# A change to a kernel

A Trainium2 kernel in raw Bass. Each change is traced through the code before it is run; then its result is given, and at the end why.

## The inputs

The reference program's inputs, by name, type and shape:

~~~text
x: float32 [8192, 16]
src: int32 [262144]
dst: int32 [262144]
edge_attr_9: float32 [262144, 9]
edge_type_8: int32 [262144]
L0_gnn_weights: int32 [3]
L0_gnn_W1: float32 [25, 64]
L0_gnn_b1: float32 [64]
L0_gnn_W2: float32 [64, 64]
L0_gnn_b2: float32 [64]
L0_gnn_W3: float32 [80, 32]
L0_gnn_b3: float32 [32]
L0_gnn_W4: float32 [32, 10]
L0_gnn_b4: float32 [10]
L1_gnn_W1: float32 [16, 64]
L1_gnn_b1: float32 [64]
L1_gnn_W2: float32 [64, 64]
L1_gnn_b2: float32 [64]
L1_gnn_W3: float32 [64, 16]
L1_gnn_b3: float32 [16]
L2_gnn_W1: float32 [8, 16, 32]
L2_gnn_root1: float32 [16, 32]
L2_gnn_b1: float32 [32]
L2_gnn_W2: float32 [8, 32, 16]
L2_gnn_root2: float32 [32, 16]
L2_gnn_b2: float32 [16]
L3_gnn_W1: float32 [64, 32]
L3_gnn_b1: float32 [64]
L3_gnn_W2: float32 [16, 64]
L3_gnn_b2: float32 [16]
~~~

## The kernel

This version passes the check below. Parts that the changes do not touch are left out, as marked.

~~~python
import concourse.bass as bass
from concourse import mybir
from contextlib import ExitStack
import numpy as np
def gnn_stack_kernel(
    nc, x, src, dst, edge_attr, edge_type, L0_weights, L0_W1, L0_b1, L0_W2, L0_b2, L0_W3, L0_b3, L0_W4, L0_b4,
    L1_W1, L1_b1, L1_W2, L1_b2, L1_W3, L1_b3, L2_W1, L2_root1, L2_b1, L2_W2, L2_root2, L2_b2,
    L3_W1T, L3_b1, L3_W2T, L3_b2, out,
):
    fp32, bf16, fp16, i32 = mybir.dt.float32, mybir.dt.bfloat16, mybir.dt.float16, mybir.dt.int32
    ALU = mybir.AluOpType
    ACT = mybir.ActivationFunctionType
    AX = mybir.AxisListType.X
    P = 128
    N, D = x.shape
# ... lines 16 to 18 left out
    R, _, D2 = L2_W1.shape
    DA = edge_attr.shape[1]
    H = L0_W1.shape[1]
# ... lines 22 to 25 left out
    J = 64
    NC = EP // J
    SUB = 16
# ... lines 29 to 34 left out
    t_table = dram("t_table", (N, D))
# ... lines 36 to 77 left out
        def sem(self, name):
            s = self.enter_context(nc.semaphore(f"{self.tag}_{name}"))
            self.sems.append(s)
            return s
# ... lines 82 to 91 left out
        def __init__(self, eng, sem, base=0):
# ... lines 93 to 101 left out
    with ctx:
# ... lines 103 to 118 left out
        def setup():
            with Phase("su") as ph:
# ... lines 121 to 182 left out
                def _(sp):
# ... lines 184 to 193 left out
                    sp.dma_start(t_table, x).then_inc(s_x, 16)
# ... lines 195 to 207 left out
                def _(act):
# ... lines 209 to 218 left out
                    with act.Fori(0, EP // (2 * U)) as i:
                        for b in range(2):
                            act.wait_ge(s_oh, i * (8 * U) + 4 * U * b + 1)
                            act.wait_ge(s_idx, 2)
                            for k, t in enumerate((hiD, loD, hiS2, loS2)):
                                act.copy(keys[:, b, k, :], t[:, bass.ds(i * (2 * U) + b * U, U)]).then_inc(s_key, 1)
# ... lines 225 to 241 left out
                def _(v):
# ... lines 243 to 277 left out
                    ch(v.reduce_sum(col[:, 0:1], eq0[:, :], axis=AX))
# ... lines 279 to 307 left out
                    ch.link(v.reduce_sum(cntd[:, :], cnt8[:, :, :], axis=AX))
# ... lines 309 to 353 left out
        def collect(tag, S, F, carry, G, is_max=False):
            with Phase(tag) as ph:
# ... lines 356 to 366 left out
                s_g = ph.sem("gathered")
# ... lines 368 to 394 left out
                def _(g):
                    g.indirect_dma_start(out=row[:, :], out_offset=None, in_=S,
                                         in_offset=bass.IndirectOffsetOnAxis(ap=fixE[:, 0:1], axis=0)).then_inc(s_row, 16)
                    g.wait_ge(s_v, 6)
                    g.indirect_dma_start(out=S, out_offset=bass.IndirectOffsetOnAxis(ap=fixE[:, 0:1], axis=0),
                                         in_=row[:, :], in_offset=None).then_inc(s_fix, 16)
                    g.wait_ge(s_fix, 16)
                    for t in range(NT):
                        g.indirect_dma_start(out=G[:, t, :], out_offset=None, in_=S,
                                             in_offset=bass.IndirectOffsetOnAxis(ap=lastE[:, t:t + 1], axis=0)).then_inc(s_g, 16)
                    g.wait_ge(s_g, 16 * NT)
            ph.close_block()
        def windows(KP, KT, VK):
            with Phase("wn") as ph:
# ... lines 409 to 431 left out
                def _(sp):
                    sp.dma_start(rec_rows, bass.AP(rec_d.tensor, WIN, [[ROW, E // ROW], [1, WIN]])).then_inc(s_rows, 16)
# ... lines 434 to 436 left out
                def _(g):
                    g.iota(nid[:, :], pattern=[[1, NT]], base=0, channel_multiplier=NT).then_inc(s_id, 1)
                    g.wait_ge(s_rows, 16)
                    for t in range(NT):
                        g.indirect_dma_start(out=WI[:, t, :], out_offset=None, in_=rec_rows,
                                             in_offset=bass.IndirectOffsetOnAxis(ap=startR[:, t:t + 1], axis=0)).then_inc(s_w, 16)
# ... lines 443 to 496 left out
        def adjacency(KP, KT):
            with Phase("ad") as ph:
# ... lines 499 to 519 left out
                def _(v):
# ... lines 521 to 525 left out
                    with v.Fori(0, NBLK // 2) as i:
                        for b in range(2):
                            for k in range(NBT):
                                m = b * NBT + k
                                cols = bass.ds(i * (2 * CB) + m * TB, TB)
# ... lines 531 to 562 left out
                def _(sp):
                    with sp.Fori(0, NBLK // 2) as i:
                        for b in range(2):
                            sp.wait_ge(s_ev, i * (4 * NBT) + (b + 1) * (CB // EV) + 4)
                            sp.dma_start(adj[bass.ds(i * 2 + b, 1), :, :].rearrange("a p w -> (a p) w"),
# ... lines 568 to 571 left out
        def spmm(tag, X, F, VK, AG):
            with Phase(tag) as ph:
# ... lines 574 to 607 left out
                def _(sp):
                    def load(blk, k, h):
                        sp.dma_start(AB[:, k, :], adj[bass.ds(blk, 1), :, h * HT * CB:(h + 1) * HT * CB].rearrange("a p w -> (a p) w")).then_inc(s_a[k], 16)
# ... lines 611 to 623 left out
                def _(v):
# ... lines 625 to 642 left out
                    with v.Fori(0, NO // 2) as i:
                        for b in range(2):
# ... lines 645 to 648 left out
                            ov = OV[:, bass.ds(s * 2, 2), :, :, :]
# ... lines 650 to 657 left out
                    def places(c, b):
                        v.tensor_copy(VKs[:, b, :], VKb[:, bass.ds(c, 1), :].rearrange("p a g -> p (a g)")).then_inc(s_k, 1)
# ... lines 660 to 662 left out
                    def rows_out(c, b):
                        v.wait_ge(s_y, c + NO + 3)
                        v.tensor_copy(AG[:, bass.ds(c * 2, 2), :].rearrange("p t f -> p (t f)"), psY[b][:, 0:2 * F]).then_inc(s_yo, 1)
# ... lines 666 to 737 left out
        def sum_pass(tag, table, F, idxv, S, carry, weight=None):
            with Phase(tag) as ph:
                ix = ph.sb("ix", [P, 2, J], i32)
                G = ph.sb("G", [P, 2, J, F])
                kp = ph.ps("kp", [P, 2, J])
                wt = ph.ps("wt", [P, 2, J])
                s_ix = [ph.sem(f"index{b}") for b in range(2)]
                s_g = [ph.sem(f"gathered{b}") for b in range(2)]
                s_st = [ph.sem(f"stored{b}") for b in range(2)]
                s_free = ph.sem("slots_free")
                s_scan = ph.sem("scanned")
                s_v = ph.sem("vector")
                s_turn = ph.sem("turn")
                block = ph.enter_context(nc.Block())
                K = 4 if weight is not None else 2
                rows = edge_rows(S)
                @block.sync
                def _(sp):
                    sp.sem_inc(s_free, 2)
                    for b in range(2):
                        sp.dma_start(ix[:, b, :], idxv[:, b * J:(b + 1) * J]).then_inc(s_ix[b], 16)
                    def store(i, b):
                        sp.wait_ge(s_v, i * (2 * K) + K * (b + 1) + 1)
                        sp.dma_start(rows[:, bass.ds(i * (2 * J * F) + b * J * F, J * F)],
                                     G[:, b, :, :].rearrange("p j f -> p (j f)")).then_inc(s_st[b], 16)
                    with sp.Fori(0, NC // 2 - 1) as i:
                        for b in range(2):
                            store(i, b)
                            sp.wait_ge(s_st[b], i * 16 + 16)
                            sp.sem_inc(s_free, 1)
                            sp.dma_start(ix[:, b, :], idxv[:, bass.ds(i * (2 * J) + (2 + b) * J, J)]).then_inc(s_ix[b], 16)
                    for b in range(2):
                        c = NC - 2 + b
                        sp.wait_ge(s_v, K * (c + 1) + 1)
                        sp.dma_start(rows[:, c * J * F:(c + 1) * J * F],
                                     G[:, b, :, :].rearrange("p j f -> p (j f)")).then_inc(s_st[b], 16)
                    for b in range(2):
                        sp.wait_ge(s_st[b], 16 * (NC // 2))
                @block.gpsimd
                def _(g):
                    with g.Fori(0, NC // 2) as i:
                        for b in range(2):
                            g.wait_ge(s_ix[b], i * 16 + 16)
                            g.wait_ge(s_free, i * 2 + b + 1)
                            g.sem_inc(s_turn, 1)
                            for j in range(J):
                                g.indirect_dma_start(out=G[:, b, j, :], out_offset=None, in_=table,
                                                     in_offset=bass.IndirectOffsetOnAxis(ap=ix[:, b, j:j + 1], axis=0)).then_inc(s_g[b], 16)
                @block.vector
                def _(v):
                    v.memset(carry[:, :], 0.0).then_inc(s_v, 1)
                    with v.Fori(0, NC // 2) as i:
                        for b in range(2):
                            ch = Chain(v, s_v, i * (2 * K) + K * b + 1)
                            ch.wait()
                            ch(v.tensor_scalar(kp[:, b, :], keep[:, bass.ds(i * (2 * J) + b * J, J)], 1.0, None, ALU.mult))
                            if weight is not None:
                                ch(v.tensor_scalar(wt[:, b, :], weight[:, bass.ds(i * (2 * J) + b * J, J)], 1.0, None, ALU.mult))
                            v.wait_ge(s_g[b], i * (16 * J) + 16 * J)
                            ch.wait()
                            if weight is not None:
                                ch.link(v.tensor_tensor(G[:, b, :, :], G[:, b, :, :],
                                                        wt[:, b, :].unsqueeze(2).broadcast_to([P, J, F]), ALU.mult))
                            for f in range(F):
                                ins = v.tensor_tensor_scan(G[:, b, :, f], kp[:, b, :], G[:, b, :, f], carry[:, f:f + 1],
                                                           ALU.mult, ALU.add)
                            ins.then_inc(s_scan, 1)
                            v.wait_ge(s_scan, i * 2 + b + 1)
                            ch(v.tensor_copy(carry[:, :], G[:, b, J - 1, :]))
                            assert ch.n == K
            ph.close_block()
        def message_pass(tag, W1b, W2b, carry):
            with Phase(tag) as ph:
                ix = ph.sb("ix", [P, 2, J], i32)
                ea = ph.sb("ea", [P, 2, J * DA])
                G = ph.sb("G", [P, 2, J, 32])
                M = ph.sb("M", [P, 2, J, H])
                pen = ph.ps("pen", [P, 2, J])
                XT = ph.sb("XT", [P, 2, 512])
                HT = ph.sb("HT", [P, 2, 512])
                psT = ph.ps("psT", [P, 512])
                psH = [ph.ps(f"psH{b}", [P, 512]) for b in range(2)]
                psM = [ph.ps(f"psM{b}", [P, 1024]) for b in range(2)]
                s_ix = [ph.sem(f"index{b}") for b in range(2)]
                s_ea = [ph.sem(f"attr{b}") for b in range(2)]
                s_g = [[ph.sem(f"gathered{b}{s}") for s in range(J // SUB)] for b in range(2)]
                s_st = [ph.sem(f"stored{b}") for b in range(2)]
                s_row = ph.sem("rows_complete")
                s_t = ph.sem("transposed")
                s_xt = ph.sem("xt")
                s_m1 = ph.sem("hidden")
                s_h = ph.sem("relu")
                s_m2 = ph.sem("messages")
                s_ev = ph.sem("messages_out")
                s_scan = ph.sem("scanned")
                s_v = ph.sem("vector")
                s_turn = ph.sem("turn")
                block = ph.enter_context(nc.Block())
                NS = J // SUB
                rows = edge_rows(S64)
                @block.sync
                def _(sp):
                    for b in range(2):
                        sp.sem_inc(s_st[b], 16)
                    def load_index(b, cols):
                        sp.dma_start(ix[:, b, :], srcv[:, cols]).then_inc(s_ix[b], 16)
                    def load_attr(b, acols):
                        sp.dma_start(ea[:, b, :], attrv[:, acols]).then_inc(s_ea[b], 16)
                    for b in range(2):
                        load_index(b, slice(b * J, (b + 1) * J))
                        load_attr(b, slice(b * J * DA, (b + 1) * J * DA))
                    with sp.Fori(0, NC // 2 - 1) as i:
                        for b in range(2):
                            for s in range(NS):
                                sp.wait_ge(s_g[b][s], i * (16 * SUB) + 16 * SUB)
                            load_index(b, bass.ds(i * (2 * J) + (2 + b) * J, J))
                            sp.wait_ge(s_row, i * 2 + b + 5)
                            load_attr(b, bass.ds(i * (2 * J * DA) + (2 + b) * J * DA, J * DA))
                            sp.wait_ge(s_v, i * 4 + 2 * b + 3)
                            sp.dma_start(rows[:, bass.ds(i * (2 * J * H) + b * J * H, J * H)],
                                         M[:, b, :, :].rearrange("p j f -> p (j f)")).then_inc(s_st[b], 16)
                    for b in range(2):
                        c = NC - 2 + b
                        sp.wait_ge(s_v, 2 * (c + 1) + 1)
                        sp.dma_start(rows[:, c * J * H:(c + 1) * J * H],
                                     M[:, b, :, :].rearrange("p j f -> p (j f)")).then_inc(s_st[b], 16)
                    for b in range(2):
                        sp.wait_ge(s_st[b], 16 * (NC // 2) + 16)
                @block.gpsimd
                def _(g):
                    for b in range(2):
                        g.memset(G[:, b, :, :], 0.0).then_inc(s_row, 1)
                    g.wait_ge(s_row, 2)
                    for b in range(2):
                        g.memset(G[:, b, :, D + DA:D + DA + 1], 1.0).then_inc(s_row, 1)
                    g.wait_ge(s_row, 4)
                    with g.Fori(0, NC // 2) as i:
                        for b in range(2):
# ... lines 876 to 885 stand in the diff
                    act.wait_ge(s_row, 4)
                    with act.Fori(0, NC // 2) as i:
                        for b in range(2):
                            act.wait_ge(s_ea[b], i * 16 + 16)
                            act.wait_ge(s_t, i * (2 * NS) + NS * (b + 1))
                            act.copy(G[:, b, :, D:D + DA], ea[:, b, :].rearrange("p (j f) -> p j f", f=DA)).then_inc(s_row, 1)
                            for s in range(NS):
                                n = b * NS + s
                                act.wait_ge(s_t, i * (2 * NS) + n + 1 + 2 * NS)
                                act.copy(XT[:, s % 2, :], psT[:, :]).then_inc(s_xt, 1)
                                act.wait_ge(s_m1, i * (2 * NS) + n + 1)
                                act.wait_ge(s_m2, i * (2 * NS) + n + 1)
                                act.activation(HT[:, 0, :], psH[0][:, :], ACT.Relu).then_inc(s_h, 1)
                                act.activation(HT[:, 1, :], psH[1][:, :], ACT.Relu).then_inc(s_h, 1)
                                act.wait_ge(s_m2, i * (2 * NS) + n + 2)
                                if s == 0:
                                    act.wait_ge(s_st[b], i * 16 + 16)
                                act.copy(M[:, b, s * SUB:(s + 1) * SUB, :].rearrange("p j f -> p (j f)"),
                                         psM[s % 2][:, :]).then_inc(s_ev, 1)
                @block.tensor
                def _(pe):
                    pe.sem_inc(s_t, 2 * NS)
                    pe.sem_inc(s_m2, 1)
                    with pe.Fori(0, NC // 2) as i:
                        for b in range(2):
                            pe.wait_ge(s_row, i * 2 + b + 5)
                            for s in range(NS):
                                n = b * NS + s
                                pe.wait_ge(s_g[b][s], i * (16 * SUB) + 16 * SUB)
                                for q in range(4):
                                    o = s * SUB + 4 * q
                                    ins = pe.transpose(psT[:, q * P:(q + 1) * P],
                                                       G[:, b, o:o + 4, :].rearrange("p j f -> p (j f)"), ident[:, :])
                                ins.then_inc(s_t, 1)
                                pe.wait_ge(s_xt, i * (2 * NS) + n + 1)
                                pe.wait_ge(s_h, i * (4 * NS) + 2 * n + 1)
                                for h in range(2):
                                    ins = pe.matmul(psH[h][:, :], W1b[64 * h:64 * h + 64, :], XT[64 * h:64 * h + 64, s % 2, :],
                                                    start=True, stop=True)
                                ins.then_inc(s_m1, 1)
                                pe.wait_ge(s_h, i * (4 * NS) + 2 * n + 3)
                                for q in range(4):
                                    for h in range(2):
                                        o = (4 * q + 2 * h) * H
                                        ins = pe.matmul(psM[s % 2][:, o:o + 2 * H], HT[:, h, q * P:(q + 1) * P], W2b[:, :],
                                                        start=True, stop=True)
                                ins.then_inc(s_m2, 1)
                @block.vector
                def _(v):
                    v.memset(carry[:, :], -BIG).then_inc(s_v, 1)
                    with v.Fori(0, NC // 2) as i:
                        for b in range(2):
                            ch = Chain(v, s_v, i * 4 + 2 * b + 1)
                            ch.wait()
                            ch(v.tensor_scalar(pen[:, b, :], keep[:, bass.ds(i * (2 * J) + b * J, J)], -1.0, BIG, ALU.add, ALU.mult))
                            v.wait_ge(s_ev, i * (2 * NS) + NS * (b + 1))
                            ch.wait()
                            for f in range(H):
                                ins = v.tensor_tensor_scan(M[:, b, :, f], pen[:, b, :], M[:, b, :, f], carry[:, f:f + 1],
                                                           ALU.add, ALU.max)
                            ins.then_inc(s_scan, 1)
                            v.wait_ge(s_scan, i * 2 + b + 1)
                            ch(v.tensor_copy(carry[:, :], M[:, b, J - 1, :]))
            ph.close_block()
        def node_mlp(tag, X, Fi, Y, Fo, W2, W1=None, b1=None, Hd=None):
            with Phase(tag) as ph:
                NG = NT // GP
                Hd = Hd if W1 is not None else Fi
                bank = 512 if Fo > P else Fo
                xs = ph.sb("xs", [P, 2, GP, Fi])
                xt = ph.sb("xt", [Fi, 2, GP * P])
                ht = ph.sb("ht", [Hd, 2, GP * P])
                psX = ph.ps("psX", [Fi, GP * P])
                psH = ph.ps("psH", [Hd, GP * P])
                psY = ph.ps("psY", [P, GP, bank])
                s_x = ph.sem("staged")
                s_t = ph.sem("transposed")
                s_xt = ph.sem("xt")
                s_h = ph.sem("hidden")
                s_ht = ph.sem("relu")
                s_y = ph.sem("products")
                s_yo = ph.sem("out")
                s_turn = ph.sem("turn")
                s_turn2 = ph.sem("turn_out")
                block = ph.enter_context(nc.Block())
                src_t = ht if W1 is not None else xt
                @block.vector
                def _(v):
                    with v.Fori(0, NG // 2) as i:
                        for b in range(2):
                            v.tensor_scalar(xs[:, b, :, :], X[:, bass.ds(i * (2 * GP) + b * GP, GP), :], 1.0, None,
                                            ALU.mult).then_inc(s_x, 1)
                            v.wait_ge(s_t, i * 2 + b + 1)
                            v.wait_ge(s_y, i * 2 + b + 1)
                            if W1 is None and b1 is not None:
                                v.tensor_scalar(xt[:, b, :], psX[:, :], b1, 0.0, ALU.add, ALU.max).then_inc(s_xt, 1)
                            else:
                                v.tensor_copy(xt[:, b, :], psX[:, :]).then_inc(s_xt, 1)
                @block.scalar
                def _(act):
                    act.sem_inc(s_yo, 1)
                    with act.Fori(0, NG // 2) as i:
                        for b in range(2):
                            if W1 is not None:
                                act.wait_ge(s_h, i * 2 + b + 1)
                                act.activation(ht[:, b, :], psH[:, :], ACT.Relu, bias=b1).then_inc(s_ht, 1)
                            act.wait_ge(s_y, i * 2 + b + 2)
                            act.sem_inc(s_turn2, 1)
                            act.copy(Y[:, bass.ds(i * (2 * GP) + b * GP, GP), :], psY[:, :, 0:Fo]).then_inc(s_yo, 1)
                @block.tensor
                def _(pe):
                    pe.sem_inc(s_y, 1)
                    with pe.Fori(0, NG // 2) as i:
                        for b in range(2):
                            pe.wait_ge(s_x, i * 2 + b + 1)
                            pe.sem_inc(s_turn, 1)
# ... lines 1002 to 1057 left out
        def norm_residual(v, ch, root, Z, m, var, sq):
            ch.link(v.tensor_tensor(Z, Z, xR[:, :, :], ALU.add))
            ch.link(v.reduce_sum(m, Z, axis=AX))
# ... lines 1061 to 1063 left out
            ch.link(v.reduce_sum(var, sq, axis=AX))
# ... lines 1065 to 1071 left out
        with ExitStack() as c:
# ... lines 1073 to 1107 left out
            with nc.Fori(0, LAYERS) as layer:
                message_pass("mp", W1b, W2b, carry)
                with ExitStack() as cc:
                    G = sb(cc, "Gn0", [P, NT, H])
# ... lines 1112 to 1118 left out
                    collect("mc", S64, H, carry, G, is_max=True)
                    def aggregate(v, ch, root, ph):
                        ch(v.tensor_copy(X80[:, :, 0:D], xN[:, :, :]))
                        ch.link(v.tensor_tensor(G[:, :, :], G[:, :, :], over_t(b2n[:, :], H), ALU.add))
                        ch.link(v.scalar_tensor_tensor(X80[:, :, D:D + H], G[:, :, :], 0.0, over_f(has[:, :], H), ALU.max, ALU.mult))
                    steps("ma", aggregate)
                    node_mlp("mn", X80, D + H, Y, C4, W4s[:, :], W1=W3s[:, :], b1=b3s[:, 0:1], Hd=H3)
                    def select(v, ch, root, ph):
                        ch(v.tensor_copy(wl[:, :], wmask[:, bass.ds(layer, 1)]))
# ... lines 1128 to 1130 left out
                        ch.link(v.reduce_sum(ss[:, :], sq[:, :, :].rearrange("p (g u) f -> p g (u f)", u=USERS), axis=AX))
# ... lines 1132 to 1141 left out
                    steps("ms", select, stores=[(node_rows(t_table), flat(xN))])
# ... lines 1143 to 1195 left out
        def spread(tag, X, buf, table, first, F):
            with Phase(tag) as ph:
# ... lines 1198 to 1201 left out
                def _(g):
                    for t in range(NT):
                        g.indirect_dma_start(out=buf, out_offset=bass.IndirectOffsetOnAxis(ap=firstE[:, t:t + 1], axis=0),
                                             in_=X[:, t, :], in_offset=None).then_inc(s_s, 16)
                    g.indirect_dma_start(out=first[:, :], out_offset=None, in_=table,
                                         in_offset=bass.IndirectOffsetOnAxis(ap=dst0[:, 0:1], axis=0)).then_inc(s_f, 16)
# ... lines 1208 to 1210 left out
        def edge_weights():
            with ExitStack() as c:
# ... lines 1213 to 1215 left out
                with Phase("ew") as ph:
# ... lines 1217 to 1232 left out
                    def _(sp):
# ... lines 1234 to 1238 left out
                        with sp.Fori(0, NC // 2 - 1) as i:
                            for b in range(2):
                                sp.wait_ge(s_v, i * (2 * K) + K * (b + 1) + 1)
                                load(b, bass.ds(i * (2 * J * R) + (2 + b) * J * R, J * R), bass.ds(i * (2 * J) + (2 + b) * J, J))
                    @block.vector
                    def _(v):
                        v.wait_ge(s_c, 1)
                        v.sem_inc(s_v, 1)
                        with v.Fori(0, NC // 2) as i:
                            for b in range(2):
                                ch = Chain(v, s_v, i * (2 * K) + K * b + 1)
                                ch.wait()
                                cols = bass.ds(i * (2 * J) + b * J, J)
# ... lines 1252 to 1263 left out
                                ch(v.reduce_sum(wE[:, cols], oh[:, :, :], axis=AX))
# ... lines 1265 to 1317 left out
        def sheaf_pass(tag, first, W1q, W2q, b1c, b2n, carry, acc):
            with Phase(tag) as ph:
                C = 2 * D
                ix = ph.sb("ix", [P, 2, J], i32)
                G = ph.sb("G", [P, 2, J, D + 1])
# ... lines 1323 to 1347 left out
                psV = ph.ps("psV", [P, SUB * C])
# ... lines 1349 to 1352 left out
                s_g = [ph.sem(f"gathered{b}") for b in range(2)]
# ... lines 1354 to 1369 left out
                s_turn = ph.sem("turn")
                s_acc = ph.sem("sums")
                block = ph.enter_context(nc.Block())
                NS = J // SUB
# ... lines 1374 to 1383 left out
                def _(sp):
                    def load_index(b, c):
                        sp.dma_start(ix[:, b, :], srcv[:, bass.ds(c * J, J)]).then_inc(s_ix[b], 16)
                    def load_rows(b, c):
                        sp.dma_start(E1[:, b, :, :].rearrange("p j f -> p (j f)"), xrows[:, bass.ds(c * (J * F1), J * F1)]).then_inc(s_e1[b], 16)
                    def load_keys(b, c):
                        sp.dma_start(h8[:, b, :], hi8v[:, bass.ds(c * J, J)]).then_inc(s_k8[b], 16)
                        sp.dma_start(l8[:, b, :], lo8v[:, bass.ds(c * J, J)]).then_inc(s_k8[b], 16)
                    def store(b, c):
                        sp.wait_ge(s_v, c * KM + KM + 1)
                        sp.dma_start(rows[:, bass.ds(c * (J * D), J * D)],
# ... lines 1395 to 1400 left out
                    def turn(c, b, i):
                        sp.wait_ge(s_g[b], i * (16 * J) + 16 * J)
# ... lines 1403 to 1415 left out
                def _(g):
                    g.iota(ihi[:, :], pattern=[[1, NH8]], base=0, channel_multiplier=0).then_inc(s_c, 1)
                    def gather(i, b):
                        g.wait_ge(s_ix[b], i * 16 + 16)
                        g.wait_ge(s_mf, i * 2 + b + 1)
                        g.sem_inc(s_turn, 1)
                        for k in range(NB):
                            if k:
                                g.wait_ge(s_b, i * (2 * NB) + b * NB + k)
                                g.sem_inc(s_turn, 1)
                            for j in range(k * B8, (k + 1) * B8):
                                g.indirect_dma_start(out=G[:, b, j, :], out_offset=None, in_=t_xdeg,
                                                     in_offset=bass.IndirectOffsetOnAxis(ap=ix[:, b, j:j + 1], axis=0)).then_inc(s_g[b], 16)
# ... lines 1429 to 1432 left out
                def _(act):
                    act.sem_inc(s_vo, 1)
                    def turn(i, b):
                        c = i * 2 + b
                        act.wait_ge(s_g[b], i * (16 * J) + 16 * J)
                        act.wait_ge(s_mf, c + 1)
                        act.copy(XX[:, b, :, 0:D], G[:, b, :, 0:D]).then_inc(s_xx, 1)
                        act.wait_ge(s_xv, c * KX + KX + 1)
                        act.copy(XX[:, b, :, D:C], E1[:, b, :, 0:D]).then_inc(s_xx, 1)
                        for s in range(NS):
                            n = c * NS + s
# ... lines 1444 to 1450 left out
                            act.copy(V[:, b, s * SUB:(s + 1) * SUB, :].rearrange("p j f -> p (j f)"), psV[:, :]).then_inc(s_vo, 1)
# ... lines 1452 to 1455 left out
                def _(pe):
# ... lines 1457 to 1461 left out
                    def mlp(c, b):
                        pe.wait_ge(s_xx, c * 2 + 2)
                        for s in range(NS):
                            n = c * NS + s
                            for q in range(4):
                                o = s * SUB + 4 * q
# ... lines 1468 to 1512 left out
                def _(v):
# ... lines 1514 to 1522 left out
                    def spread_dst(c, b, i):
                        ch = Chain(v, s_xv, c * KX + 1)
                        ch.wait()
                        ch(v.tensor_scalar(kp[:, b, :], keep[:, bass.ds(c * J, J)], 1.0, None, ALU.mult))
# ... lines 1527 to 1538 left out
                    def messages(c, b, i):
                        ch = Chain(v, s_v, c * KM + 1)
                        v.wait_ge(s_vo, c * NS + NS + 1)
# ... lines 1542 to 1546 left out
                        ch.link(v.reduce_sum(n2[:, :, :], pair(PR[:, :, :]), axis=AX))
# ... lines 1548 to 1551 left out
                        ch.link(v.reduce_sum(dd[:, :, :], pair(PR[:, :, :]), axis=AX))
# ... lines 1553 to 1557 left out
                        ch.link(v.reduce_sum(dd[:, :, :], pair(PR[:, :, :]), axis=AX))
# ... lines 1559 to 1564 left out
                        ch.link(tt(MD[:, b, :, :], MD[:, b, :, :], G[:, b, :, D:D + 1].broadcast_to([P, J, D]), ALU.mult))
# ... lines 1566 to 1695 left out
~~~

## The check

Each version is built for the chip and then run in the instruction-level simulator with its race detector on. The run must end, and the outputs must be finite and agree with the reference within bounds. A version can fail by a data race, a semaphore race, a deadlock, NaN or inf, wrong values, a read of memory that it has not written, or a refusal by the build. The simulator fills memory that was never written with NaN and refuses most reads of bytes that still belong to an earlier tile.

## Change 1, to the kernel above

~~~diff
--- before.py
+++ after.py
@@ -876,10 +876,15 @@
                             g.wait_ge(s_ix[b], i * 16 + 16)
                             for s in range(NS):
                                 g.wait_ge(s_t, i * (2 * NS) + NS * b + s + 1)
-                                g.sem_inc(s_turn, 1)
-                                for j in range(s * SUB, (s + 1) * SUB):
-                                    g.indirect_dma_start(out=G[:, b, j, 0:D], out_offset=None, in_=t_table,
-                                                         in_offset=bass.IndirectOffsetOnAxis(ap=ix[:, b, j:j + 1], axis=0)).then_inc(s_g[b][s], 16)
+                                for q in range(4):
+                                    if q >= 2:
+                                        g.wait_ge(s_g[b][s], i * (16 * SUB) + 4 * SUB * (q - 1))
+                                    elif s > 0:
+                                        g.wait_ge(s_g[b][s - 1], i * (16 * SUB) + 4 * SUB * (q + 3))
+                                    g.sem_inc(s_turn, 1)
+                                    for j in range(s * SUB + 4 * q, s * SUB + 4 * q + 4):
+                                        g.indirect_dma_start(out=G[:, b, j, 0:D], out_offset=None, in_=t_table,
+                                                             in_offset=bass.IndirectOffsetOnAxis(ap=ix[:, b, j:j + 1], axis=0)).then_inc(s_g[b][s], 16)
                 @block.scalar
                 def _(act):
                     act.sem_inc(s_h, 1)
~~~

### Trace

1. The diff has one hunk, in the gpsimd block of `message_pass`. The 16 gathers of each sub-block `s` were issued in one run after `g.sem_inc(s_turn, 1)`. They are now issued in four groups of four. For `q >= 2` a wait on `s_g[b][s]` is added, and for `q < 2` with `s > 0` a wait on `s_g[b][s - 1]`. `g.sem_inc(s_turn, 1)` now runs four times per sub-block instead of once. The gathers still write `G[:, b, j, 0:D]` from `t_table` through `ix[:, b, j:j + 1]`, and each still adds 16 to `s_g[b][s]`. No tile, PSUM bank or shape changes.

2. Is the range of `j` still complete? With `SUB = 16`, `range(s * SUB + 4 * q, s * SUB + 4 * q + 4)` gives, for s=0, 0..3, 4..7, 8..11 and 12..15. For s=3 it gives 48..51 up to 60..63. All 64 columns are gathered once per b, 16 to each semaphore, so each `s_g[b][s]` still gains 16*16 = 256 per trip. The consumer waits `pe.wait_ge(s_g[b][s], i * (16 * SUB) + 16 * SUB)` and the same wait on sp are for 256, 512 and so on, and these totals match.

3. Are the added thresholds reachable? For trip 0, b=0, s=0: q=0 and q=1 have no wait, and eight gathers go out, worth 128. q=2 waits for 0 + 64*1 = 64, which the issued gathers cover. q=3 waits for 128 with 192 issued. For s=1, q=0 waits `s_g[0][0]` >= 64*3 = 192 with 256 issued, and q=1 waits for 256 with 256 issued. The same holds for s=2 and s=3. At b=1, s=0, the first two groups again have no wait, and `s_g[1][0]` is a separate semaphore. In a middle trip, i=5, the base is 1280: q=2 waits for 1344 with 1280 + 128 = 1408 issued. In the last trip, i = NC/2 - 1, the pattern is the same above a base of 256*i. Each wait asks only for increments already issued on this queue, so no new cycle arises and none of these waits can block for ever.

4. Does the other gate still hold? `g.wait_ge(s_t, i * (2 * NS) + NS * b + s + 1)` stays in front of all four groups. pe seeds `s_t` with 2*NS = 8. At i=0 the thresholds are 1..8, met by the seed. At i=1, b=0, s=0 the threshold is 9, met by the first transpose group of trip 0, which read `G[:, 0, 0:16, :]`. Overwriting these rows is therefore ordered behind their reader. The groups lie inside that same sub-block, so the data side is intact.

5. Does the index buffer stay ordered? sp reloads `ix[:, b, :]` after waiting for all four `s_g[b][s]` at full count, so all 64 gathers that read it have completed. gpsimd then waits `s_ix[b]` >= i*16 + 16 before the next use. The split leaves this alone, and `DA` columns written by scalar lie outside `0:D`.

6. Does anything count `s_turn`? In the printed `message_pass` no engine waits on it. It only rises, by 4 per sub-block now, which is 32 per trip. The close of the phase is left out, so its clearing of semaphores cannot be seen.

7. What exactly does the wait at q=2 prove? Take trip 0, b=0, s=0. Eight gathers are in flight, q=0 with j=0..3 and q=1 with j=4..7, and all eight add to the same `s_g[0][0]`. No wait separates them. The wait is `>= 64`, the worth of four complete gathers. The Trainium skill's page on DMA states that a transfer's 16 increments come one from each of the engines, that engines finish independently, and that two DMAs in flight sharing one semaphore can meet a threshold before the earlier one has landed. So 64 may be reached by j=0..3, or by partial increments from all eight, for instance eight from each. Nothing on the gpsimd queue settles which of these it is.

8. Is the ambiguity removed by queue order? The same page says that placing DMAs on one queue does not order their completion, and that nothing orders them across the engines. The issue order j=0..7 therefore gives no completion order. The wait at q=3 for 128 has the same defect: twelve gathers, worth 192, are issued, and only the wait of step 7 lies among them. At s=1, q=0 the threshold is 192 out of 256 issued on `s_g[0][0]`, so again any mixture of the last increments can meet it. Only the wait at q=1 with `s > 0` asks for the full 256 and is unambiguous.

9. Did the code before the change have such waits here? Its consumers wait for 256 per trip with exactly 256 issued. The next trip's increments to that semaphore come only after pe has passed its own wait and sp has reloaded `ix` after its waits. Every printed wait on a gather semaphore was for a complete set. The per-slot lists `s_ix[b]`, `s_st[b]` and `s_g[b][s]` keep transfers of different slots apart. The added partial thresholds, 64, 128 and 192 past the base, are of a different kind.

10. Could the partial waits be harmless because nothing reads data on their strength? For data they are: after q=2's wait, gpsimd only issues gathers to other columns, and pe still waits for 256. Numbers would thus stay right, and no memory race follows. The check has a semaphore side as well, and a wait which different increments can meet is a fault there even when the following instructions use no landed bytes. The ambiguous wait is a real one in the program.

11. Operand legality: `wait_ge` and `sem_inc` on gpsimd with `i * (16 * SUB) + const` have the same form as the neighbouring waits. `s_g[b][s - 1]` is guarded by `s > 0`, so no negative index picks s=3. There is no new memory, and the build has nothing to refuse that the printed lines show.

12. Weighing: totals, coverage, deadlock and data order all close. What remains is the partial wait of steps 7 and 8, met first at i=0, b=0, s=0, q=2, where `s_g[0][0] >= 64` can be satisfied by increments of eight unordered gathers. It is present on every run of the first trip. The forecast is a semaphore race; the remaining doubt is whether the detector objects to a wait that only throttles. Wrong values, NaN and a hang are not expected.

Verdict before the run: it fails with a semaphore race (chance of passing: 21 in 100).

### Result

The version failed with a semaphore race.

~~~text
SemaphoreRace: Pool (I-830) waits for semaphore $121 mp_gathered00 >= 64, which can be met by Pool (I-802) (incremented it to 16), Pool (I-805) (incremented it to 32), Pool (I-808) (incremented it to 48), Pool (I-811) (incremented it to 64) and also by Pool (I-815) (incremented it to 80), Pool (I-818) (incremented it to 96), Pool (I-821) (incremented it to 112), Pool (I-824) (incremented it to 128): on hardware the wait may pass after either.
~~~

## Trying a fix

Steps 7 and 8 found it: Pool's wait for mp_gathered00 >= 64 at `q=2` can be met by I-802 to I-811 or by I-815 to I-824. Each of Pool's partial waits can be given a semaphore on which only the group it waits for is outstanding, if group `q` counts on `s_g[b][q]`.

~~~diff
--- before.py
+++ after.py
@@ -879,11 +879,11 @@
                                 for q in range(4):
                                     if q >= 2:
-                                        g.wait_ge(s_g[b][s], i * (16 * SUB) + 4 * SUB * (q - 1))
+                                        g.wait_ge(s_g[b][q - 2], i * (16 * SUB) + 4 * SUB * (s + 1))
                                     elif s > 0:
-                                        g.wait_ge(s_g[b][s - 1], i * (16 * SUB) + 4 * SUB * (q + 3))
+                                        g.wait_ge(s_g[b][q + 2], i * (16 * SUB) + 4 * SUB * s)
                                     g.sem_inc(s_turn, 1)
                                     for j in range(s * SUB + 4 * q, s * SUB + 4 * q + 4):
                                         g.indirect_dma_start(out=G[:, b, j, 0:D], out_offset=None, in_=t_table,
-                                                             in_offset=bass.IndirectOffsetOnAxis(ap=ix[:, b, j:j + 1], axis=0)).then_inc(s_g[b][s], 16)
+                                                             in_offset=bass.IndirectOffsetOnAxis(ap=ix[:, b, j:j + 1], axis=0)).then_inc(s_g[b][q], 16)
                 @block.scalar
                 def _(act):
@@ -917,5 +917,6 @@
                             for s in range(NS):
                                 n = b * NS + s
-                                pe.wait_ge(s_g[b][s], i * (16 * SUB) + 16 * SUB)
+                                for q in range(4):
+                                    pe.wait_ge(s_g[b][q], i * (16 * SUB) + 4 * SUB * (s + 1))
                                 for q in range(4):
                                     o = s * SUB + 4 * q
~~~

Each group adds 64 to `s_g[b][q]`, and the next group on that semaphore is issued only after Pool has waited for this one. Four groups still give 256 per trip, so the waits of sp hold unchanged. The new risk is in pe: later increments are not ordered after its partial waits, only after the increments counted, which is also safe. No semaphore is added, and Pool waits only for gathers already issued, so a pass is likely. Chance of passing: 86 in 100.

The patched version passed the check.

The run confirms that Pool's throttle waits and the partial waits in pe pass together; the patched version was not run on a chip. The patch cures the fault and gives up none of the split. "the next group on that semaphore is issued only after Pool has waited for this one" fails for the `s = 3` groups with `q = 2` and `q = 3`: Pool does not wait for them before it issues the next group on their semaphore, in the next trip; sp's wait for 256, through `s_ix[b]`, holds that trip back.

## Why change 1 failed

The deciding rule is in the message and on the Trainium skill's DMA page: DMAs that share a semaphore and are in flight together finish independently, one queue does not order their completion, and a partial count does not show which has landed. In the kernel before the change the same gathers also shared this semaphore, but pe and sp waited for 256, all that a trip issues to it.

On a chip the wait could really pass early, but it only throttles issue. The groups write other columns, while pe and sp still wait for the full 256, so by the code data would stay right (not run).

The trace in hindsight. The forecast was right, and by the true cause; steps 7 and 8 decided it. Recounted: 192 issued at `q = 3`, thresholds 192 and 256 for `s > 0`, 1344 against 1408 at i=5, and 32 `s_turn` increments per trip all hold.

The doubt left in step 12, whether the detector objects to a wait that only throttles, is settled: it does. The waits at `q = 3` and at `q = 0` with `s > 0` have the same defect but were not reached. In the patched version each of Pool's throttle waits asks for all that has been issued to its semaphore. Step 6 rested on the left-out close of the phase, without effect.

To carry over. When a change adds a wait for part of the DMA increments outstanding on one semaphore, count what can have been issued to it by then: unless the increments beyond the threshold are ordered after the wait, or after those that it counts, different DMAs can meet it, even if the wait only throttles.
